# A change to a kernel

A Trainium2 kernel in raw Bass. Each change is traced through the code before it is run; then its result is given, and at the end why.

## The inputs

From the reference program:

~~~python
kernel_name = 'mk_macaron_d1_jaxref_r8_b7d470'
_drawn_inputs = setup_inputs
def setup_inputs(seed: int=0):
    np.random.seed(seed)
    _w = jnp.asarray
    def _L0_attn_setup():
        import jax, jax.numpy as jnp
        import numpy as np
        B, T, C = (4, 512, 128)
        H = 16
        D = C // H
        W_SCALE = 0.02
        key = jax.random.key(seed)
        ks = jax.random.split(key, 9)
        inp = {'x': jax.random.normal(ks[0], (B, T, C), dtype=jnp.float32)}
        for i, nm in enumerate(['q', 'k', 'v', 'o']):
            inp[f'W{nm}'] = jax.random.normal(ks[1 + i], (C, C), dtype=jnp.float32) * W_SCALE
            inp[f'b{nm}'] = jnp.zeros((C,), dtype=jnp.float32)
        return inp
    _L0_attn_in = _L0_attn_setup()
    def _L0_ffn_setup():
        import jax, jax.numpy as jnp
        import numpy as np
        E = 8
        K = 2
        CAP_FACTOR = 1.0
        key = jax.random.key(seed)
        k0, k1, k2, k3 = jax.random.split(key, 4)
        B, S, M, H = (4, 256, 128, 512)
        x = jax.random.normal(k0, (B, S, M), jnp.float32)
        wg = jax.random.normal(k1, (M, E), jnp.float32) * 0.02
        w1 = jax.random.normal(k2, (E, M, H), jnp.float32) * 0.02
        b1 = jnp.zeros((E, H), jnp.float32)
        w2 = jax.random.normal(k3, (E, H, M), jnp.float32) * 0.02
        b2 = jnp.zeros((E, M), jnp.float32)
        return {'x': x, 'wg': wg, 'w1': w1, 'b1': b1, 'w2': w2, 'b2': b2}
    _L0_ffn_in = _L0_ffn_setup()
    _d = {'L0_attn_x': _L0_attn_in['x'], 'L0_attn_Wq': _L0_attn_in['Wq'], 'L0_attn_bq': _L0_attn_in['bq'], 'L0_attn_Wk': _L0_attn_in['Wk'], 'L0_attn_bk': _L0_attn_in['bk'], 'L0_attn_Wv': _L0_attn_in['Wv'], 'L0_attn_bv': _L0_attn_in['bv'], 'L0_attn_Wo': _L0_attn_in['Wo'], 'L0_attn_bo': _L0_attn_in['bo'], 'L0_ffn_wg': _L0_ffn_in['wg'], 'L0_ffn_w1': _L0_ffn_in['w1'], 'L0_ffn_b1': _L0_ffn_in['b1'], 'L0_ffn_w2': _L0_ffn_in['w2'], 'L0_ffn_b2': _L0_ffn_in['b2']}
    _x0 = _d['L0_attn_x']
    _d['L0_attn_x'] = jax.random.normal(jax.random.fold_in(jax.random.key(seed), 1), (8, 512, 128), dtype=_x0.dtype)
    del _x0
    return _d
def setup_inputs(seed=0):
    import zlib
    import numpy as np
    out = dict(_drawn_inputs(seed))
    spreads = {'L0_attn_bq': (0.0, 2.0),
     'L0_attn_bk': (0.0, 2.0),
     'L0_attn_bv': (0.0, 0.369),
     'L0_attn_bo': (0.0, 0.1),
     'L0_ffn_b1': (0.0, 0.381),
     'L0_ffn_b2': (0.0, 0.1)}
    factors = {'L0_attn_Wq': 37.826, 'L0_attn_Wk': 23.844, 'L0_attn_Wv': 8.0}
    for name, (base, spread) in spreads.items():
        noise = np.random.default_rng([zlib.crc32(name.encode()), seed]).standard_normal(out[name].shape)
        drawn = base * np.exp(spread * noise) if base else spread * noise
        out[name] = jnp.asarray(drawn.astype(out[name].dtype))
    for name, factor in factors.items():
        out[name] = (out[name] * factor).astype(out[name].dtype)
    return out
~~~

## The kernel

This version passes the check below. Parts that the changes do not touch are left out, as marked.

~~~python
import concourse.bass as bass
from concourse import mybir
from contextlib import ExitStack
F32 = mybir.dt.float32
F32R = mybir.dt.float32r
BF16 = mybir.dt.bfloat16
I32 = mybir.dt.int32
ALU = mybir.AluOpType
ACT = mybir.ActivationFunctionType
AX = mybir.AxisListType.X
P = 128
NB, SEQ, C = 8, 512, 128
N = NB * SEQ
NT = N // P
GT = SEQ // P
NG = NT // GT
E, K, H = 8, 2, 512
HC = H // P
LD = 13
EARLY = (NG // 2, NG // 2)
XB = 4
RB = 4
CAP = K * N // E
NCH = CAP // P
NSB = E * CAP // 512
HEADS, HD = 16, 8
EPS = 1e-5
FAR = -3e38
RSQRT_SEED = 1597463007.0
NEG_EIGHTH_SEED = RSQRT_SEED - 3 * 2.0 ** 23 - 2.0 ** 31
class Chain:
    def __init__(self, eng, sem):
        self.eng, self.sem, self.n = eng, sem, 0
    def add(self, ins):
        ins.then_inc(self.sem, 1)
        self.n += 1
    def wait(self, n=None):
        self.eng.wait_ge(self.sem, self.n if n is None else n)
    def then(self, ins):
        self.add(ins)
        self.wait()
def finish(steps):
    for _ in steps:
        pass
def macaron(nc, x_in, Wq, bq, Wk, bk, Wv, bv, Wo, bo, wg, w1, b1, w2, b2, out):
    ctx = ExitStack()
    with ctx:
        def sb(name, shape, dt=F32):
            return ctx.enter_context(nc.sbuf_tensor(name, shape, dt))
        def scoped(stage, name, shape, dt=F32):
            return stage.enter_context(nc.sbuf_tensor(name, shape, dt))
        def sem(name):
            return ctx.enter_context(nc.semaphore(name))
        def sems(name, n):
            return [sem(f"{name}{i}") for i in range(n)]
        xf = x_in.rearrange("b s c -> (b s) c")
        of = out.rearrange("b s c -> (b s) c")
        xn_dram = nc.dram_tensor("xn_dram", (N, C), F32, kind="Internal").ap()
        y_dram = nc.dram_tensor("y_dram", (E * CAP, C), F32, kind="Internal").ap()
        def rows(dram, at, tiles=GT):
            return dram[bass.ds(at, tiles * P), :].rearrange("(t p) c -> p t c", p=P)
# ... lines 62 to 76 left out
        WT = sb("WT", [P, 4, C])
# ... lines 78 to 97 left out
        psum = ctx.enter_context(nc.psum_tensor("psum", [P, 8, 512], F32))
# ... lines 99 to 149 left out
        def row_scalars(ch, dve, t0, t1, others=iter(())):
            ts = slice(t0, t1)
            st, v, half, y, a = stats[:, ts], *(nw[:, q, ts] for q in range(4))
            def then(ins):
                ch.add(ins)
                done = ch.n
                next(others, None)
                ch.wait(done)
            ch.wait()
# ... lines 159 to 161 left out
            ch.add(dve.tensor_tensor(a, a, a, ALU.mult))
            then(dve.tensor_scalar(mean[:, ts], half, 0.5, None, ALU.mult))
            then(dve.scalar_tensor_tensor(a, a, C / 4, y, ALU.mult, ALU.add))
            then(dve.tensor_scalar(a, a, 1.0 / C, None, ALU.mult))
            ch.add(dve.tensor_scalar(v, a, EPS, None, ALU.add))
            then(dve.tensor_scalar(half, a, -0.5, -0.5 * EPS, ALU.mult, ALU.add))
            then(dve.tensor_scalar(y.bitcast(I32), v.bitcast(I32), -0.5, RSQRT_SEED, ALU.mult, ALU.add))
# ... lines 169 to 173 left out
        def row_statistics(ch, dve, groups):
            for g in groups:
                dve.wait_ge(x_arrived[g % 4], 16 * (g // 4 + 1))
                for t in range(GT * g, GT * g + GT):
                    ch.add(dve.bn_stats(stats[:, t], x_sb[:, t]))
                    yield
        NBIAS = E * HC + E + 1
        def turn_bank(g):
            return bank[0] if g % 2 == 0 else bank[1]
        def transpose_weights(pe):
            pe.wait_ge(small_in[0], 64)
            for j in range(4):
                nc.tensor.transpose(bank[4][:, j * P:(j + 1) * P], wraw[:, j], ident[:])
            pe.wait_ge(small_in[1], 16 * 6)
            nc.tensor.transpose(bank[5][:, 0:NBIAS], brows[:], ident[0:NBIAS, 0:NBIAS]).then_inc(WT_ps, 1)
        PARTS = (0, NG // 2, NG)
        def logit_bank(g):
            return bank[2] if g < PARTS[1] else bank[6]
        def bias_pairs(dve, ch):
            dve.wait_ge(small_in[1], 16 * 6)
            ch.then(dve.tensor_copy(bhi[:], brow[:]))
            ch.add(dve.tensor_tensor(blo[:], brow[:], bhi[:].bitcast(F32), ALU.subtract))
            ch.then(dve.tensor_scalar(bsum[:], bhi[:].bitcast(F32), part01[:, 0:1], None, ALU.mult))
            ch.then(dve.scalar_tensor_tensor(bpair[:], blo[:].bitcast(F32), part01[:, 1:2], bsum[:], ALU.mult, ALU.add))
        class Route:
# ... lines 199 to 247 left out
            def buffer_free(self, eng, g):
                G = NG * self.f + g
                if g >= XB:
                    eng.wait_ge(xn_stored[g % XB], 16 * (G // XB))
                    eng.wait_ge(turned, G - XB + 1)
            def scalar_norm(self, act, between=lambda g: None):
                f = self.f
                def norm(g):
                    act.wait_ge(rstd_done, 2 * f + (1 if g < EARLY[f] else 2))
                    self.buffer_free(act, g)
                    t = GT * g + GT - 1
                    nc.scalar.activation(self.xns[:, g % XB, GT - 1], x_sb[:, t], ACT.Identity,
                                         bias=nmr[:, t:t + 1], scale=rstd[:, t:t + 1]).then_inc(norm_act, 1)
                def xnT_out(g):
                    act.wait_ge(turned, NG * f + g + 1)
                    if g >= 2:
                        act.wait_ge(logits_done, NG * f + g - 1)
                    nc.scalar.copy(self.xnT[:, g % 2], turn_bank(g)[:]).then_inc(xnT_ready, 1)
                def logT_out(g):
                    act.wait_ge(logits_done, NG * f + g + 1)
                    if g >= 2:
                        act.wait_ge(logits_turned, NG * f + g - 1)
                    nc.scalar.copy(self.logT[:, g % 2], bank[3 + g % 2][0:E]).then_inc(logT_ready, 1)
# ... lines 271 to 280 left out
            def scalar_gate(self, act):
                act.wait_ge(gap_done, self.f + 1)
                nc.scalar.activation(self.e2[:], self.gap[:], ACT.Exp).then_inc(exp_gap, 1)
            def tensor(self, pe):
                f = self.f
                def turn(g):
                    pe.wait_ge(norm_dve, NG * f + g + 1)
                    pe.wait_ge(norm_act, NG * f + g + 1)
                    if g >= 2:
                        pe.wait_ge(xnT_ready, NG * f + g - 1)
                    for t in range(GT):
                        last = nc.tensor.transpose(turn_bank(g)[:, t * P:(t + 1) * P], self.xns[:, g % XB, t], ident[:])
                    last.then_inc(turned, 1)
                def logits(g):
                    pe.wait_ge(xnT_ready, NG * f + g + 1)
                    if g >= 2:
                        pe.wait_ge(logT_ready, NG * f + g - 1)
                    nc.tensor.matmul(bank[3 + g % 2][0:E], wg_sb[:], self.xnT[:, g % 2], start=True, stop=True).then_inc(logits_done, 1)
                def logits_back(g):
                    pe.wait_ge(logT_ready, NG * f + g + 1)
                    for t in range(GT * g, GT * g + GT):
                        last = nc.tensor.transpose(logit_bank(g)[:, t * E:(t + 1) * E], self.logT[:, g % 2, (t % GT) * P:(t % GT + 1) * P], ident[0:E, 0:E])
                    last.then_inc(logits_turned, 1)
# ... lines 304 to 319 left out
                for q in range(4):
                    Q = 4 * f + q
# ... lines 322 to 332 left out
            def gpsimd_columns(self, gp):
                f = self.f
                gp.wait_ge(hi_known, f + 1)
                for k in range(K):
                    mine = self.hi_oh[:, k * NT:(k + 1) * NT]
                    nc.gpsimd.tensor_tensor(mine, mine, token_id[:].unsqueeze(2).to_broadcast([P, NT, NCH]), ALU.mult).then_inc(hi_step, 1)
                gp.wait_ge(hi_step, K * (f + 1))
                for q in range(1, 4):
                    self.expert_columns(gp, q)
            def expert_columns(self, eng, q):
                js = slice(16 * q, 16 * q + 16)
                by_pair = self.choice[:].rearrange("p e k t -> p (k t) e")
                eng.tensor_tensor(self.hi_tok[:, js].rearrange("p j (e h) -> p j e h", e=E),
                                  by_pair[:, js].unsqueeze(3).to_broadcast([P, 16, E, NCH]),
                                  self.hi_oh[:, js].unsqueeze(2).to_broadcast([P, 16, E, NCH]), ALU.mult).then_inc(hi_ready[min(q, 1)], 1)
            def scalar_rows(self, act, ch):
                f = self.f
                act.wait_ge(slots_known, f + 1)
                for q in range(4):
                    Q = 4 * f + q
                    for j in range(16 - LD):
                        at = 16 * q + LD + j
                        ch.add(nc.scalar.activation(self.away[:, q % 2, j], iota_lo[:], ACT.Abs, bias=self.nlof[:, at:at + 1]))
                    ch.wait()
                    if Q >= 2:
                        act.wait_ge(lo_used, Q - 1)
                    nc.scalar.activation(self.lo[:, q % 2, LD:], self.away[:, q % 2], ACT.Relu, bias=1.0, scale=-1.0).then_inc(lo_act, 1)
            def top2(self, dve, ch, part):
                ts = slice(GT * PARTS[part], GT * PARTS[part + 1])
# ... lines 362 to 376 left out
            def vector(self, dve, ch):
# ... lines 378 to 406 left out
                ch.then(dve.tensor_copy(self.at_i[:], self.at[:]))
                ch.then(dve.tensor_scalar(self.at_i[:], self.at_i[:], P - 1, None, ALU.bitwise_and))
                ch.then(dve.tensor_copy(self.lof[:], self.at_i[:]))
                ch.then(dve.tensor_tensor(self.hif[:], self.at[:], self.lof[:], ALU.subtract))
                dve.tensor_scalar(self.nlof[:], self.lof[:], -1.0, None, ALU.mult).then_inc(slots_known, 1)
                dve.tensor_tensor(self.hi_oh[:], self.hif[:].unsqueeze(2).to_broadcast([P, K * NT, NCH]),
                                  iota_hi[:].unsqueeze(1).to_broadcast([P, K * NT, NCH]), ALU.is_equal).then_inc(hi_known, 1)
                for q in range(4):
                    Q = 4 * f + q
# ... lines 416 to 419 left out
                    if q == 0:
                        dve.wait_ge(hi_step, K * f + 1)
                        self.expert_columns(dve, 0)
                ch.then(dve.tensor_scalar(self.valid[:], self.at[:], float(CAP), None, ALU.is_lt))
                ch.then(dve.tensor_tensor(self.slotf[:], self.at[:], self.valid[:], ALU.mult))
                ch.then(dve.tensor_tensor(slot[:].rearrange("p k t -> p (k t)"), self.slotf[:], self.base[:], ALU.add))
                dve.wait_ge(exp_gap, f + 1)
                gf = lambda k: gate[:, k]
                ch.then(dve.tensor_scalar(self.top[:], e2[:], 1.0, None, ALU.add))
                ch.then(dve.reciprocal(gap[:], self.top[:]))
                dve.wait_ge(lo_used, 4 * (f + 1))
# ... lines 431 to 437 left out
        class Experts:
            def __init__(self, f, stage):
                self.f, self.b = f, NSB * f
                new = lambda name, shape, dt=F32: scoped(stage, f"{name}_{f}", shape, dt)
                self.xg = new("xg", [P, 4, GT, C])
                self.xh = new("xh", [P, 2, 512], F32R)
                self.xl = new("xl", [P, 2, 512], F32R)
                self.hf = new("hf", [P, HC, 512])
                self.hh = new("hh", [P, 2, HC, 512], F32R)
                self.hl = new("hl", [P, 2, HC, 512], F32R)
                self.yT = new("yT", [P, 512])
                self.y_sb = new("y_sb", [P, 2, GT, C])
            def schedule(self, eng, step):
                step(0, 0)
                step(0, 1)
                if self.f == 0:
                    for r in range(2, 6):
                        step(0, r)
                with eng.Fori(1 if self.f == 0 else 0, 3) as i:
                    for r in range(2, 6):
                        step(i, r)
                for r in range(2, 6):
                    step(3, r)
            @staticmethod
            def has(i, r, d):
                if isinstance(i, int):
                    return 0 <= 4 * i + r - d < NSB
                return True
            def sync(self, sp):
                def step(i, r):
                    s = 4 * i + r
                    if self.has(i, r, 2):
                        sp.wait_ge(y_ready, self.b + s - 1)
                        sp.dma_start(rows(y_dram, (s - 2) * 512), self.y_sb[:, r % 2]).then_inc(y_stored[r % 2], 16)
                    if r % 2 == 0 and not (isinstance(i, int) and (s < 2 or s + 2 >= NSB)):
                        slot_ = (r // 2 + 1) % 2
                        sp.wait_ge(hl_free, self.b + s)
                        sp.dma_start(wst[slot_][:].bitcast(F32), wres[:, bass.ds(2 * i + r // 2 + 1, 1)].rearrange("p a w n -> p (a w) n").bitcast(F32)).then_inc(w_loaded[slot_], 16)
                        sp.wait_ge(yT_ready, self.b + s)
                        sp.dma_start(bst[slot_][:], bcol[:, bass.ds((2 * i + r // 2 + 1) * (HC + 1), HC + 1)]).then_inc(w_loaded[slot_], 16)
# ... lines 478 to 480 left out
            def gpsimd(self, gp):
                for s in range(NSB):
                    S = self.b + s
                    if S >= 4:
                        gp.wait_ge(xT_ready, S - 3)
                    for t in range(GT):
                        j = GT * s + t
                        gp.indirect_dma_start(out=self.xg[:, s % 4, t], out_offset=None, in_=xn_dram,
                                              in_offset=bass.IndirectOffsetOnAxis(ap=gidx[:, j:j + 1], axis=0)).then_inc(gathered[s % 4], 16)
            def tensor(self, pe):
                f, b = self.f, self.b
                def turn(i, r):
                    pe.wait_ge(gathered[r % 4], 64 * (4 * f + i + r // 4 + 1))
                    if not (isinstance(i, int) and b + 4 * i + r == 0):
                        pe.wait_ge(xl_ready, b + 4 * i + r)
                    for t in range(GT):
                        last = nc.tensor.transpose(bank[0][:, t * P:(t + 1) * P], self.xg[:, r % 4, t], ident[:])
                    last.then_inc(xT_ready, 1)
                def up(i, r, c):
                    w = wst[(r // 2) % 2]
                    s = 4 * i + r
                    if c == 0:
                        pe.wait_ge(xl_ready, b + s + 1)
                        pe.wait_ge(w_loaded[(r // 2) % 2], 32 * (4 * f + i + r // 4 + 1))
                    pe.wait_ge(hf_ready[c], b + s)
                    at = slice(c * P, (c + 1) * P)
                    nc.tensor.matmul(bank[1 + c][:], w[:, 0, at], self.xh[:, r % 2], start=True, stop=False)
                    nc.tensor.matmul(bank[1 + c][:], w[:, 0, at], self.xl[:, r % 2], start=False, stop=False)
                    nc.tensor.matmul(bank[1 + c][:], w[:, 2, at], self.xh[:, r % 2], start=False, stop=True).then_inc(h_ready[c], 1)
# ... lines 510 to 522 left out
                def back(i, r):
                    s = 4 * i + r
                    pe.wait_ge(yT_ready, b + s + 1)
                    pe.wait_ge(y_ready, b + s)
                    for t in range(GT):
                        last = nc.tensor.transpose(bank[6][:, t * P:(t + 1) * P], self.yT[:, t * P:(t + 1) * P], ident[:])
                    last.then_inc(ytr_ready, 1)
                def step(i, r):
                    for c in range(HC):
                        if self.has(i, r, 0):
                            up(i, r, c)
                        if c == 1 and self.has(i, r, 2):
                            back(i, r - 2)
                        if self.has(i, r, 1):
                            down(i, r - 1, c)
                        if c == 0 and self.has(i, r, -1):
                            turn(i, r + 1)
# ... lines 540 to 542 left out
                f, b = self.f, self.b
                def high(i, r):
                    act.wait_ge(xT_ready, b + 4 * i + r + 1)
                    nc.scalar.copy(self.xh[:, r % 2], bank[0][:]).then_inc(xh_ready, 1)
                def step(i, r):
                    s = 4 * i + r
                    if self.has(i, r, 2):
                        act.wait_ge(hl_free, b + s - 1)
                        act.wait_ge(ytr_ready, b + s - 2)
                        nc.scalar.activation(self.yT[:], bank[5 + 2 * (r % 2)][:], ACT.Identity,
                                             bias=bst[(r // 2 + 1) % 2][:, HC:HC + 1]).then_inc(yT_ready, 1)
                    for c in range(HC):
                        if self.has(i, r, 0):
                            act.wait_ge(h_ready[c], b + s + 1)
                            act.wait_ge(hl_ready[c], b + s)
                            bias = bst[(r // 2) % 2][:, c:c + 1]
                            one = nc.scalar.activation(self.hf[:, c], bank[1 + c][:], ACT.Relu, bias=bias)
                            if c == HC - 1:
                                one = nc.scalar.activation(self.hh[:, r % 2, c], bank[1 + c][:], ACT.Relu, bias=bias)
                            one.then_inc(hf_ready[c], 1)
                        if c == 0 and self.has(i, r, -1):
                            high(i, r + 1)
                high(0, 0)
                self.schedule(act, step)
            def vector(self, dve):
                f, b = self.f, self.b
                def low(i, r):
                    dve.wait_ge(xh_ready, b + 4 * i + r + 1)
                    dve.tensor_tensor(self.xl[:, r % 2], bank[0][:], self.xh[:, r % 2].bitcast(F32), ALU.subtract).then_inc(xl_ready, 1)
                def step(i, r):
                    s = 4 * i + r
                    here = self.has(i, r, 0)
                    def h_high(c):
                        dve.wait_ge(hf_ready[c], b + s + 1)
                        dve.tensor_copy(self.hh[:, r % 2, c], self.hf[:, c]).then_inc(hh_ready[c], 1)
                    def h_low(c):
                        if c < HC - 1:
                            dve.wait_ge(hh_ready[c], b + s + 1)
                        else:
                            dve.wait_ge(hf_ready[c], b + s + 1)
                        dve.tensor_tensor(self.hl[:, r % 2, c], self.hf[:, c], self.hh[:, r % 2, c].bitcast(F32), ALU.subtract).then_inc(hl_ready[c], 1)
                    if here:
                        h_high(0)
                    if self.has(i, r, 2):
                        u = r % 2
                        dve.wait_ge(ytr_ready, b + s - 1)
                        dve.wait_ge(y_stored[u], 16 * (8 * f + 2 * i + (r - 2) // 2))
                        dve.tensor_copy(self.y_sb[:, u].rearrange("p t c -> p (t c)"), bank[6][:]).then_inc(y_ready, 1)
                    if here:
                        h_low(0)
                    if self.has(i, r, -1):
                        low(i, r + 1)
                    if here:
                        h_high(1)
                        h_low(1)
                        h_high(2)
                        h_low(2)
                        h_low(3)
                low(0, 0)
                self.schedule(dve, step)
        hl_free = sem("hl_free")
        ones_col = sem("ones_col")
        an_stats = sem("an_stats")
        an_scale = sem("an_scale")
        an_ready = sem("an_ready")
        an_turned = sem("an_turned")
        anT_ready = sem("anT_ready")
        q_ready = sem("q_ready")
        q_split = sem("q_split")
        q_parts = sem("q_parts")
        qT_ready = sem("qT_ready")
        kv_ready = sem("kv_ready")
        k_split = sem("k_split")
        k_parts = sem("k_parts")
        v_copied = sem("v_copied")
        k_rows = sem("k_rows")
        keysum_ready = sem("keysum_ready")
        kv_masked = sem("kv_masked")
        num_ready = sem("num_ready")
        den_step = sem("den_step")
        att_ready = sem("att_ready")
        att_turned = sem("att_turned")
        attT_ready = sem("attT_ready")
        o_ready = sem("o_ready")
        x_summed = sem("x_summed")
        YB = 4
        class Gather:
            def __init__(self, stage, f):
                self.f = f
                self.yg = scoped(stage, f"yg_{f}", [P, YB, K, GT, C])
            def gpsimd(self, gp):
                f = self.f
                for n in range(NG):
                    G = NG * f + n
                    for k in range(K):
                        if G >= YB:
                            gp.wait_ge(yg_used[k], G - YB + 1)
                        for t in range(GT):
                            gp.indirect_dma_start(out=self.yg[:, n % YB, k, t], out_offset=None, in_=y_dram,
                                                  in_offset=bass.IndirectOffsetOnAxis(ap=slot[:, k, GT * n + t:GT * n + t + 1], axis=0)).then_inc(yg_in[k][n % YB], 16)
        class Attention:
            STEPS = NG + 2
            def __init__(self, stage, gather):
                new = lambda name, shape: scoped(stage, name, shape)
                self.yg = gather.yg
                self.an = new("an", [P, 2, GT, C])
                self.anT = new("anT", [P, 2, SEQ])
                self.qe = new("qe", [P, 2, SEQ])
                self.ke = new("ke", [P, 2, GT, C])
                self.qT = new("qT", [P, 2, SEQ])
                self.kk = new("kk", [P, 2, GT, C])
                self.vv = new("vv", [P, 2, GT, C + 1])
                self.kv = new("kv", [P, 2, C + HEADS])
                self.den = new("den", [P, 2, GT, HEADS])
                self.att = new("att", [P, 2, GT, C])
                self.attT = new("attT", [P, 2, SEQ])
                self.sta = new("sta", [P, 2, GT, 6])
                self.agg = new("agg", [P, 2, GT, 2])
                self.nwa = new("nwa", [P, 2, 3, GT])
                self.rsa = new("rsa", [P, 2, 2, GT])
            def tensor(self, pe):
                def turn(n):
                    pe.wait_ge(an_ready, n + 1)
                    if n >= 1:
                        pe.wait_ge(anT_ready, n)
                    for t in range(GT):
                        last = nc.tensor.transpose(bank[0][:, t * P:(t + 1) * P], self.an[:, n % 2, t], ident[:])
                    last.then_inc(an_turned, 1)
                def q(n):
                    pe.wait_ge(anT_ready, n + 1)
                    if n >= 1:
                        pe.wait_ge(qT_ready, n)
                    nc.tensor.matmul(bank[1][:], WT[:, 0], self.anT[:, n % 2], start=True, stop=True).then_inc(q_ready, 1)
                def kv(n):
                    if n >= 1:
                        pe.wait_ge(k_rows, n)
                        pe.wait_ge(v_copied, n)
                    pair = bpair[:, 0:2].rearrange("a w c -> a (w c)").unsqueeze(1).to_broadcast([2, 2, 2 * C])
                    for b in range(2):
                        nc.tensor.matmul(bank[2 + b].rearrange("p (t c) -> p t c", t=2), ones2[:], pair, start=True, stop=False)
                        for t in (2 * b, 2 * b + 1):
                            last = nc.tensor.matmul(bank[2 + b][:, t % 2 * 256:t % 2 * 256 + 256], self.anT[:, n % 2, t * P:(t + 1) * P],
                                                    WT[:, 1:3].rearrange("p w c -> p (w c)"), start=False, stop=(t % 2 == 1))
                    last.then_inc(kv_ready, 1)
                def keysum(n):
                    pe.wait_ge(k_rows, n + 1)
                    pe.wait_ge(v_copied, n + 1)
                    if n == 0:
                        pe.wait_ge(ones_col, 1)
                    else:
                        pe.wait_ge(att_ready, n)
                    for t in range(GT):
                        last = nc.tensor.matmul(bank[4][:, 0:C + 1], self.kk[:, n % 2, t], self.vv[:, n % 2, t], start=(t == 0), stop=(t == GT - 1))
                    last.then_inc(keysum_ready, 1)
                def query(n):
                    pe.wait_ge(kv_masked, 2 * n + 2)
                    pe.wait_ge(qT_ready, n + 1)
                    for t in range(GT):
                        last = nc.tensor.matmul(answers[:, t, 0:C + HEADS], self.qT[:, n % 2, t * P:(t + 1) * P], self.kv[:, n % 2], start=True, stop=True)
                    last.then_inc(num_ready, 1)
                def turn_out(n):
                    pe.wait_ge(att_ready, n + 1)
                    if n >= 1:
                        pe.wait_ge(attT_ready, n)
                    for t in range(GT):
                        last = nc.tensor.transpose(bank[6][:, t * P:(t + 1) * P], self.att[:, n % 2, t], ident[:])
                    last.then_inc(att_turned, 1)
                def project(n):
                    if n >= 1:
                        pe.wait_ge(x_summed, n)
                    nc.tensor.matmul(bank[7].rearrange("p (t c) -> p t c", c=C), ones2[:], bpair[:, 2].unsqueeze(1).to_broadcast([2, GT, C]), start=True, stop=False)
                    pe.wait_ge(attT_ready, n + 1)
                    for t in range(GT):
                        at = slice(t * P, (t + 1) * P)
                        last = nc.tensor.matmul(bank[7][:, at], self.attT[:, n % 2, at], WT[:, 3], start=False, stop=(t == GT - 1))
                    last.then_inc(o_ready, 1)
                for s in range(self.STEPS):
                    front, middle, late = s < NG, 1 <= s <= NG, 2 <= s <= NG + 1
                    if late:
                        turn_out(s - 2)
                    if middle:
                        keysum(s - 1)
                    if late:
                        project(s - 2)
                    if middle:
                        query(s - 1)
                    if front:
                        turn(s)
                        q(s)
                        kv(s)
            def scalar(self, act):
                def norm(n):
                    act.wait_ge(an_scale, n + 1)
                    if n >= 2:
                        act.wait_ge(an_turned, n - 1)
                    for t in range(GT):
                        last = nc.scalar.activation(self.an[:, n % 2, t], x_sb[:, GT * n + t], ACT.Identity,
                                                    bias=self.rsa[:, n % 2, 1, t:t + 1], scale=self.rsa[:, n % 2, 0, t:t + 1])
                    last.then_inc(an_ready, 1)
                def anT_out(n):
                    act.wait_ge(an_turned, n + 1)
                    if n >= 2:
                        act.wait_ge(kv_ready, n - 1)
                    nc.scalar.copy(self.anT[:, n % 2], bank[0][:]).then_inc(anT_ready, 1)
                def q_act(n):
                    u = n % 2
                    act.wait_ge(q_ready, n + 1)
                    if n >= 2:
                        act.wait_ge(qT_ready, n - 1)
                    nc.scalar.activation(self.qe[:, u], bank[1][:], ACT.Relu, bias=nbq[:], scale=-1.0).then_inc(q_split, 1)
                    act.wait_ge(q_split, n + 1)
                    nc.scalar.activation(self.qe[:, u], self.qe[:, u], ACT.Exp, scale=-1.0).then_inc(q_parts, 1)
                def k_act(n):
                    u = n % 2
                    act.wait_ge(kv_ready, n + 1)
                    if n >= 2:
                        act.wait_ge(k_rows, n - 1)
                        act.wait_ge(keysum_ready, n - 1)
                    nc.scalar.activation(self.ke[:, u], keys_values[:, :, 0], ACT.Relu, scale=-1.0).then_inc(k_split, 1)
                    nc.scalar.copy(self.vv[:, u, :, 0:C], keys_values[:, :, 1]).then_inc(v_copied, 1)
                    act.wait_ge(k_split, n + 1)
                    nc.scalar.activation(self.ke[:, u], self.ke[:, u], ACT.Exp, scale=-1.0).then_inc(k_parts, 1)
                def attT_out(n):
                    act.wait_ge(att_turned, n + 1)
                    if n >= 2:
                        act.wait_ge(o_ready, n - 1)
                    nc.scalar.copy(self.attT[:, n % 2], bank[6][:]).then_inc(attT_ready, 1)
                for s in range(self.STEPS):
                    if 1 <= s <= NG:
                        q_act(s - 1)
                        k_act(s - 1)
                    if 2 <= s <= NG + 1:
                        attT_out(s - 2)
                    if s < NG:
                        norm(s)
                        anT_out(s)
            def vector(self, dve, ch):
                def add_rows(n, k):
                    dve.wait_ge(yg_in[k][n % YB], 64 * (n // YB + 1))
                    if k == 1:
                        dve.wait_ge(yg_used[0], n + 1)
                    for t in range(GT):
                        at = GT * n + t
                        last = dve.scalar_tensor_tensor(x_sb[:, at], self.yg[:, n % YB, k, t], gate[:, k, at:at + 1], x_sb[:, at], ALU.mult, ALU.add)
                    last.then_inc(yg_used[k], 1)
                def an_statistics(n):
                    dve.wait_ge(yg_used[1], n + 1)
                    if n >= 2:
                        dve.wait_ge(an_ready, n - 1)
                    for t in range(GT):
                        last = dve.bn_stats(self.sta[:, n % 2, t], x_sb[:, GT * n + t])
                    last.then_inc(an_stats, 1)
                def scale_steps(n):
                    u = n % 2
                    v, y, a = (self.nwa[:, u, q] for q in range(3))
                    dve.wait_ge(an_stats, n + 1)
                    for t in range(GT):
                        ch.add(dve.bn_aggr(self.agg[:, u, t], self.sta[:, u, t]))
                    done = ch.n
                    yield
                    ch.wait(done)
                    ch.add(dve.tensor_scalar(v, self.agg[:, u, :, 1], EPS, None, ALU.add))
                    done = ch.n
                    yield
                    ch.wait(done)
                    ch.add(dve.tensor_scalar(y.bitcast(I32), v.bitcast(I32), -0.5, NEG_EIGHTH_SEED, ALU.mult, ALU.add))
                    done = ch.n
                    yield
                    for square in (64.0, 16.0, 4.0):
                        ch.wait(done)
                        ch.add(dve.scalar_tensor_tensor(a, y, square, y, ALU.mult, ALU.mult))
                        done = ch.n
                        yield
                        ch.wait(done)
                        ch.add(dve.tensor_tensor(a, a, v, ALU.mult))
                        done = ch.n
                        yield
                        ch.wait(done)
                        to = self.rsa[:, u, 0] if square == 4.0 else y
                        ch.add(dve.scalar_tensor_tensor(to, a, -3.0, y, ALU.add, ALU.mult))
                        done = ch.n
                        yield
                    ch.wait(done)
                    dve.scalar_tensor_tensor(self.rsa[:, u, 1], self.agg[:, u, :, 0], -1.0, self.rsa[:, u, 0], ALU.mult, ALU.mult).then_inc(an_scale, 1)
                    yield
                def k_sum(n):
                    dve.wait_ge(k_parts, n + 1)
                    dve.wait_ge(v_copied, n + 1)
                    if n >= 2:
                        dve.wait_ge(keysum_ready, n - 1)
                    dve.scalar_tensor_tensor(self.kk[:, n % 2], keys_values[:, :, 0], 1.0, self.ke[:, n % 2], ALU.add, ALU.max).then_inc(k_rows, 1)
                def q_sum(n):
                    dve.wait_ge(q_parts, n + 1)
                    if n >= 2:
                        dve.wait_ge(num_ready, n - 1)
                    dve.scalar_tensor_tensor(self.qT[:, n % 2], bank[1][:], bq1[:], self.qe[:, n % 2], ALU.add, ALU.max).then_inc(qT_ready, 1)
                def kv_mask(n):
                    u = n % 2
                    dve.wait_ge(keysum_ready, n + 1)
                    if n >= 2:
                        dve.wait_ge(num_ready, n - 1)
                    dve.tensor_tensor(self.kv[:, u, 0:C], bank[4][:, 0:C], block_mask[:], ALU.mult).then_inc(kv_masked, 1)
                    dve.tensor_tensor(self.kv[:, u, C:C + HEADS], head_mask[:], bank[4][:, C:C + 1].to_broadcast([P, HEADS]), ALU.mult).then_inc(kv_masked, 1)
                def den_max(n):
                    dve.wait_ge(num_ready, n + 1)
                    dve.tensor_scalar(self.den[:, n % 2], answers[:, :, C:C + HEADS], 1e-6, None, ALU.max).then_inc(den_step, 1)
                def den_inverse(n):
                    dve.wait_ge(den_step, 2 * n + 1)
                    dve.reciprocal(self.den[:, n % 2], self.den[:, n % 2]).then_inc(den_step, 1)
                def divide(n):
                    u = n % 2
                    dve.wait_ge(den_step, 2 * n + 2)
                    if n >= 2:
                        dve.wait_ge(att_turned, n - 1)
                    dve.tensor_tensor(self.att[:, u].rearrange("p t (h d) -> p t h d", d=HD), answers[:, :, 0:C].rearrange("p t (h d) -> p t h d", d=HD),
                                      self.den[:, u].unsqueeze(3).to_broadcast([P, GT, HEADS, HD]), ALU.mult).then_inc(att_ready, 1)
                def residual(n):
                    dve.wait_ge(o_ready, n + 1)
                    xb = x_sb[:, GT * n:GT * n + GT]
                    dve.tensor_tensor(xb, bank[7].rearrange("p (t c) -> p t c", c=C), xb, ALU.add).then_inc(x_summed, 1)
                def statistics(n):
                    dve.wait_ge(x_summed, n + 1)
                    for t in range(GT * n, GT * n + GT):
                        ch.add(dve.bn_stats(stats[:, t], x_sb[:, t]))
                add_rows(0, 0)
                for s in range(self.STEPS):
                    front, middle, late = s < NG, 1 <= s <= NG, 2 <= s <= NG + 1
                    scale = iter(())
                    if front:
                        add_rows(s, 1)
                        an_statistics(s)
                        scale = scale_steps(s)
                    next(scale, None)
                    if late:
                        den_max(s - 2)
                        next(scale, None)
                        den_inverse(s - 2)
                        next(scale, None)
                        divide(s - 2)
                        next(scale, None)
                    if middle:
                        q_sum(s - 1)
                        next(scale, None)
                    if s == NG + 1:
                        row_scalars(ch, dve, 0, GT * EARLY[1])
                    finish(scale)
                    if middle:
                        k_sum(s - 1)
                        kv_mask(s - 1)
                    if s + 1 < NG:
                        add_rows(s + 1, 0)
                    if late:
                        residual(s - 2)
                        statistics(s - 2)
        chain = [None]
        def dve_chain(dve):
            if chain[0] is None:
                chain[0] = Chain(dve, dve_step)
            chain[0].eng = dve
            return chain[0]
        act_steps = [None]
        def act_chain(act):
            if act_steps[0] is None:
                act_steps[0] = Chain(act, act_step)
            act_steps[0].eng = act
            return act_steps[0]
        with ExitStack() as stage, nc.Block() as block:
            route = Route(0, stage)
            wexp_raw = scoped(stage, "wexp_raw", [P, RB, 2, H])
            wraw = scoped(stage, "wraw", [P, 4, C])
            brows = scoped(stage, "brows", [NBIAS, P])
            def load_expert(eng, e):
                eng.dma_start(wexp_raw[:, e % RB, 0], w1[e]).then_inc(exp_raw_in[e], 16)
                eng.dma_start(wexp_raw[:, e % RB, 1].rearrange("p (c m) -> p c m", m=C), w2[e].rearrange("(c p) m -> p c m", p=P)).then_inc(exp_raw_in[e], 16)
            @block.sync
            def _(sp):
                for g in range(NG):
                    if g >= 4:
                        sp.wait_ge(x_arrived[g % 4], 16)
                    sp.dma_start(x_sb[:, g * GT:(g + 1) * GT, :], rows(xf, g * SEQ)).then_inc(x_arrived[g % 4], 16)
                for e in range(RB):
                    load_expert(sp, e)
                route.sync(sp)
            @block.gpsimd
            def _(gp):
                ch = Chain(gp, const_chain)
                ch.add(nc.gpsimd.memset(ident[:], 0.0))
                ch.add(nc.gpsimd.memset(tri[:], 1.0))
                ch.add(nc.gpsimd.memset(head_mask[:], 1.0))
                ch.add(nc.gpsimd.memset(ones_row[:], 1.0))
                ch.add(nc.gpsimd.memset(part01[:], 0.0))
                ch.add(nc.gpsimd.memset(ones_bf[:], 1.0))
                ch.then(nc.gpsimd.memset(carry[:], 1.0))
                fl = dict(allow_small_or_imprecise_dtypes=True)
                ch.add(nc.gpsimd.affine_select(out=ident[:], in_=ident[:], compare_op=ALU.not_equal, fill=1.0, base=0, pattern=[[-1, P]], channel_multiplier=1))
                ch.add(nc.gpsimd.affine_select(out=tri[:], in_=tri[:], compare_op=ALU.is_ge, fill=0.0, base=0, pattern=[[1, P]], channel_multiplier=-1))
                ch.add(nc.gpsimd.affine_select(out=part01[:], in_=part01[:], compare_op=ALU.not_equal, fill=1.0, base=0, pattern=[[-1, 2]], channel_multiplier=1))
                ch.add(nc.gpsimd.memset(carry[:, :, 0:1], 0.0))
                ch.then(nc.gpsimd.affine_select(out=head_mask[:], in_=head_mask[:], compare_op=ALU.is_ge, fill=0.0, base=0, pattern=[[-HD, HEADS]], channel_multiplier=1))
                ch.then(nc.gpsimd.affine_select(out=head_mask[:], in_=head_mask[:], compare_op=ALU.is_ge, fill=0.0, base=HD - 1, pattern=[[HD, HEADS]], channel_multiplier=-1))
                ch.add(nc.gpsimd.tensor_copy(block_mask[:].rearrange("p (h d) -> p h d", d=HD), head_mask[:].unsqueeze(2).to_broadcast([P, HEADS, HD])))
                ch.add(nc.gpsimd.iota(iota_lo[:], pattern=[[1, P]], base=0, channel_multiplier=0, **fl))
                ch.add(nc.gpsimd.iota(prefer[:], pattern=[[-1, E]], base=E, channel_multiplier=0, **fl))
                ch.add(nc.gpsimd.iota(iota_hi[:], pattern=[[P, NCH]], base=0, channel_multiplier=0, **fl))
                ch.add(nc.gpsimd.iota(expert_base[:], pattern=[[CAP, E]], base=0, channel_multiplier=0, **fl))
                ch.then(nc.gpsimd.iota(token_id[:], pattern=[[P, NT]], base=0, channel_multiplier=1, **fl))
                nc.gpsimd.tensor_copy(ones2[:], ones_row[:]).then_inc(consts, 1)
                for j, W in enumerate((Wq, Wk, Wv, Wo)):
                    gp.dma_start(wraw[:, j], W).then_inc(small_in[0], 16)
                gp.dma_start(brows[0:E * HC], b1.rearrange("e (c p) -> (e c) p", p=P)).then_inc(small_in[1], 16)
                gp.dma_start(brows[E * HC:E * HC + E], b2).then_inc(small_in[1], 16)
                gp.dma_start(brows[NBIAS - 1:NBIAS], bq.rearrange("(a n) -> a n", a=1)).then_inc(small_in[1], 16)
                for j, bias in enumerate((bk, bv, bo)):
                    gp.dma_start(brow[:, j], bias.rearrange("(a n) -> a n", a=1).to_broadcast([2, C])).then_inc(small_in[1], 16)
                for e in range(E):
                    if e == E - 2:
                        route.gpsimd_columns(gp)
                    gp.wait_ge(exp_hi, e + 1)
                    nc.gpsimd.tensor_tensor(wres[:, e, 2:4], wexp_raw[:, e % RB], wres[:, e, 0:2].bitcast(F32), ALU.subtract).then_inc(exp_lo, 1)
            @block.scalar
            def _(act):
                act.dma_start(wg_sb[:], wg).then_inc(small_in[2], 16)
                def high_part(e):
                    act.wait_ge(exp_raw_in[e], 32)
                    nc.scalar.copy(wres[:, e, 0:2], wexp_raw[:, e % RB]).then_inc(exp_hi, 1)
                route.scalar_norm(act, lambda g: high_part(g - 1) if 1 <= g <= RB else None)
                act.wait_ge(WT_ps, 1)
                nc.scalar.copy(WT[:].rearrange("p w c -> p (w c)"), bank[4][:]).then_inc(WT_sb, 1)
                by_expert = bcol[:, 0:E * (HC + 1)].rearrange("p (e c) -> p e c", c=HC + 1)
                nc.scalar.copy(by_expert[:, :, 0:HC], bank[5][:, 0:E * HC].rearrange("p (e c) -> p e c", c=HC))
                nc.scalar.copy(by_expert[:, :, HC], bank[5][:, E * HC:E * HC + E])
                nc.scalar.activation(bq1[:], bank[5][:, NBIAS - 1:NBIAS], ACT.Identity, bias=1.0)
                nc.scalar.mul(nbq[:], bank[5][:, NBIAS - 1:NBIAS], -1.0).then_inc(WT_sb, 1)
                for e in range(RB, E):
                    high_part(e)
                route.scalar_gate(act)
                route.scalar_rows(act, act_chain(act))
            @block.tensor
            def _(pe):
                pe.wait_ge(consts, 1)
                pe.wait_ge(small_in[2], 16)
                route.tensor(pe)
            @block.vector
            def _(dve):
                ch = dve_chain(dve)
                finish(row_statistics(ch, dve, range(EARLY[0])))
                late = row_statistics(ch, dve, range(EARLY[0], NG))
                row_scalars(ch, dve, 0, GT * EARLY[0], late)
                finish(late)
                route.vector(dve, ch)
        def experts_block(f):
            with ExitStack() as stage, nc.Block() as block:
                experts = Experts(f, stage)
                @block.sync
                def _(sp):
                    experts.sync(sp)
                @block.gpsimd
                def _(gp):
                    experts.gpsimd(gp)
                @block.tensor
                def _(pe):
                    experts.tensor(pe)
                @block.scalar
                def _(act):
                    experts.scalar(act)
                @block.vector
                def _(dve):
                    experts.vector(dve)
        experts_block(0)
        with ExitStack() as stage, nc.Block() as block:
            gather = Gather(stage, 0)
            attention = Attention(stage, gather)
            @block.gpsimd
            def _(gp):
                nc.gpsimd.memset(attention.vv[:, :, :, C:C + 1], 1.0).then_inc(ones_col, 1)
                gather.gpsimd(gp)
            @block.tensor
            def _(pe):
                attention.tensor(pe)
            @block.scalar
            def _(act):
                attention.scalar(act)
            @block.vector
            def _(dve):
                attention.vector(dve, dve_chain(dve))
        with ExitStack() as stage, nc.Block() as block:
            route = Route(1, stage)
            @block.sync
            def _(sp):
                route.sync(sp)
            @block.scalar
            def _(act):
                route.scalar_norm(act)
                route.scalar_gate(act)
                route.scalar_rows(act, act_chain(act))
            @block.gpsimd
            def _(gp):
                route.gpsimd_columns(gp)
            @block.tensor
            def _(pe):
                route.tensor(pe)
            @block.vector
            def _(dve):
                route.vector(dve, dve_chain(dve))
        experts_block(1)
        with ExitStack() as stage, nc.Block() as block:
            gather = Gather(stage, 1)
            last = scoped(stage, "last", [P, 2, GT, C])
            @block.gpsimd
            def _(gp):
                gather.gpsimd(gp)
            @block.vector
            def _(dve):
                for n in range(NG):
                    u = n % 2
                    for k in range(K):
                        dve.wait_ge(yg_in[k][n % YB], 64 * ((NG + n) // YB + 1))
                        if k == 1:
                            dve.wait_ge(yg_used[0], NG + n + 1)
                        elif n >= 2:
                            dve.wait_ge(out_stored[u], 16 * (n // 2))
                        for t in range(GT):
                            at = GT * n + t
                            one = dve.scalar_tensor_tensor(last[:, u, t], gather.yg[:, n % YB, k, t], gate[:, k, at:at + 1],
                                                           x_sb[:, at] if k == 0 else last[:, u, t], ALU.mult, ALU.add)
                        one.then_inc(yg_used[k], 1)
            @block.sync
            def _(sp):
                for n in range(NG):
                    sp.wait_ge(yg_used[1], NG + n + 1)
                    sp.dma_start(rows(of, n * SEQ), last[:, n % 2]).then_inc(out_stored[n % 2], 16)
                for u in range(2):
                    sp.wait_ge(out_stored[u], 16 * NG // 2)
_INS = ["L0_attn_x", "L0_attn_Wq", "L0_attn_bq", "L0_attn_Wk", "L0_attn_bk", "L0_attn_Wv", "L0_attn_bv", "L0_attn_Wo",
        "L0_attn_bo", "L0_ffn_wg", "L0_ffn_w1", "L0_ffn_b1", "L0_ffn_w2", "L0_ffn_b2"]
_OUTS = [((8, 512, 128), "float32")]
def kernel(**inputs):
# ... lines 1080 to 1085 left out
    for name in _INS:
        a = _np.ascontiguousarray(inputs[name])
        arrays[f"in_{name}"] = a
        args.append(nc.dram_tensor(f"in_{name}", a.shape, _mybir.dt.from_np(a.dtype), kind="ExternalInput").ap())
    for i, (shape, dtype) in enumerate(_OUTS):
        args.append(nc.dram_tensor(f"out_{i}", shape, _mybir.dt.from_np(_np.dtype(dtype)), kind="ExternalOutput").ap())
# ... lines 1092 to 1095 left out
~~~

## The check

Each version is built for the chip and then run in the instruction-level simulator with its race detector on. The run must end, and the outputs must be finite and agree with the reference within bounds. A version can fail by a data race, a semaphore race, a deadlock, NaN or inf, wrong values, a read of memory that it has not written, or a refusal by the build. The simulator fills memory that was never written with NaN and refuses most reads of bytes that still belong to an earlier tile.

## Change 1, to the kernel above

~~~diff
--- before.py
+++ after.py
@@ -874,11 +874,7 @@
                         scale = scale_steps(s)
                     next(scale, None)
                     if late:
-                        den_max(s - 2)
-                        next(scale, None)
-                        den_inverse(s - 2)
-                        next(scale, None)
-                        divide(s - 2)
+                        residual(s - 2)
                         next(scale, None)
                     if middle:
                         q_sum(s - 1)
@@ -892,8 +888,11 @@
                     if s + 1 < NG:
                         add_rows(s + 1, 0)
                     if late:
-                        residual(s - 2)
                         statistics(s - 2)
+                    if middle:
+                        den_max(s - 1)
+                        den_inverse(s - 1)
+                        divide(s - 1)
         chain = [None]
         def dve_chain(dve):
             if chain[0] is None:
~~~

### Trace

1. The hunks.
 - Hunk 1, vector step `s`, `late`: `den_max(s - 2)`, `den_inverse(s - 2)`, `divide(s - 2)` and two `next(scale, None)` calls go; `residual(s - 2)` takes their place. It touches `bank[7]`, `x_sb`, `o_ready`, `x_summed`.
 - Hunk 2, end of step `s`: `residual(s - 2)` goes and `statistics(s - 2)` stays. Under `middle`, `den_max(s - 1)`, `den_inverse(s - 1)`, `divide(s - 1)` come last, touching `answers`, `den`, `att`, `num_ready`, `den_step`, `att_turned`, `att_ready`.

2. New vector order for `s`: `add_rows(s,1)`, `an_statistics(s)`, first scale step, `residual(s-2)`, `q_sum(s-1)`, rest of scale, `k_sum(s-1)`, `kv_mask(s-1)`, `add_rows(s+1,0)`, `statistics(s-2)`, then `den_max`, `den_inverse`, `divide` of `s-1`. The tensor order is printed and unchanged: `turn_out(s-2)`, `keysum(s-1)`, `project(s-2)`, `query(s-1)`, `turn(s)`, `q(s)`, `kv(s)`.

3. Trip s=0. The vector engine runs `add_rows(0,1)`, `an_statistics(0)`, the scale steps (`an_scale` 1) and `add_rows(1,0)`. Scalar runs `norm(0)` and `anT_out(0)`; tensor runs `turn(0)`, `q(0)`, `kv(0)`. Nothing moved is active, so the trip completes.

4. Trip s=1, the moved divide. `residual` is not active. `q_sum(0)` needs `q_parts` 1, from `q_act(0)` in scalar step 1, fed by `q_ready` 1. `k_sum(0)` needs `k_parts` 1 and `v_copied` 1, from `k_act(0)`, and raises `k_rows` to 1. `keysum(0)` then passes on `k_rows` 1, `v_copied` 1, `ones_col` 1, and `kv_mask(0)` raises `kv_masked` to 2. Does `den_max(0)` wait on something behind it? It needs `num_ready` 1 from `query(0)`, whose `kv_masked` 2 and `qT_ready` 1 are both already issued. `den_step` goes 1, 2, and `divide(0)` sets `att_ready` 1. Closed.

5. Rest of tensor step 1: `turn(1)` needs `an_ready` 2, from `norm(1)` after `an_scale` 2, which vector step 1 supplied at `finish(scale)`. `q(1)` needs `qT_ready` 1 and `kv(1)` needs `k_rows` 1; both hold. Tensor reaches step 2 with `k_rows` at 1.

6. Trip s=2, the moved residual. Vector `residual(0)` starts with `dve.wait_ge(o_ready, n + 1)`, that is `o_ready` >= 1. The only increment is `last.then_inc(o_ready, 1)` in `project(0)`, tensor step 2. Is that reachable? Tensor first runs `turn_out(0)`, which passes on `att_ready` 1. Next is `keysum(1)`, whose first line is `pe.wait_ge(k_rows, n + 1)`, so `k_rows` >= 2.

7. Who raises `k_rows` to 2? Only `k_sum` carries `.then_inc(k_rows, 1)`, and the second one is `k_sum(1)`. In vector step 2 it stands after `residual(0)` and `q_sum(1)`. The Trainium skill's page on the big picture gives every engine its own instruction stream and program counter, synchronised only by semaphores; a vector stream stopped at its wait cannot reach `k_sum(1)`. Tensor likewise stays before `project(0)` while `keysum(1)` waits.
 The cycle: `residual(0)` -> `o_ready` 1 -> `project(0)` -> behind `keysum(1)` -> `k_rows` 2 -> `k_sum(1)` -> behind `residual(0)`.

8. Could other engines break it? Scalar in step 2 runs `q_act(1)`, `k_act(1)` (`k_rows` 1 suffices), then `attT_out(0)`; none of them raises `k_rows` or `o_ready`. The old placement had `residual(s - 2)` after `k_sum(s - 1)`, so this wait had its supplier ahead of it. The cycle stands on every schedule.

9. Remaining places. Is the earlier `divide` overwritten by the next query? `keysum(n)` still waits `att_ready` n before `query(n)`, which closes it. Reuse of `att` half `u` is guarded by `att_turned` n-1, raised in tensor step n; that supplier also lies ahead. Dropping `next` calls loses no scale step, since `finish(scale)` drains the generator. `statistics(n)` keeps its `x_summed` wait. Line s=NG+1 has no `keysum`, so it would not block, but it is never reached. The omitted part of `row_scalars` plays no part in this block before the stop.

10. Weighing. The operands are unchanged, so no build-rule or space question arises, and no race precedes s=2. The crossed waits of vector and tensor in step 2 are certain and come first: the forecast is a deadlock in the attention block, with `o_ready` at 0 and `k_rows` at 1.

Verdict before the run: it deadlocks (chance of passing: 2 in 100).

### Result

The version deadlocked.

~~~text
DeadlockException: Deadlock detected!
simulate(): machine quiescent with 17 timeline(s) still parked — deadlock:
  core 0 I-2399: parked on SemWait { wait: SyncWait { sync_type: semaphore, id: 186, ant_name: Some("yg_used0"), wait_mode: sem_ge_imm, wait_value: Some(4), wait_reg: None }, receive_overhead_ns: 8 }
  core 0 I-2475: parked on SemWait { wait: SyncWait { sync_type: semaphore, id: 205, ant_name: Some("k_rows"), wait_mode: sem_ge_imm, wait_value: Some(2), wait_reg: None }, receive_overhead_ns: 12 }
  core 0 I-2800: parked on SemWait { wait: SyncWait { sync_type: semaphore, id: 193, ant_name: Some("an_scale"), wait_mode: sem_ge_imm, wait_value: Some(3), wait_reg: None }, receive_overhead_ns: 4 }
  core 0 I-3074: parked on SemWait { wait: SyncWait { sync_type: semaphore, id: 213, ant_name: Some("o_ready"), wait_mode: sem_ge_imm, wait_value: Some(1), wait_reg: None }, receive_overhead_ns: 7 }
[cut]
~~~

## Trying a fix

Steps 6 and 7 found it: I-3074 at `o_ready` 1 is `residual(0)`, and I-2475 at `k_rows` 2 is `keysum(1)`, standing before `project(0)`. Issuing `project` ahead of `keysum` breaks the cycle and keeps the early residual; moving `residual` back would undo it.

~~~diff
--- before.py
+++ after.py
@@ -721,9 +721,8 @@
                     if late:
                         turn_out(s - 2)
-                    if middle:
-                        keysum(s - 1)
                     if late:
                         project(s - 2)
                     if middle:
+                        keysum(s - 1)
                         query(s - 1)
                     if front:
~~~

`project(s - 2)` now needs `x_summed` s-2 and `attT_ready` s-1. The former comes from vector step s-1; the latter follows `turn_out(s - 2)`, with `q_act` and `k_act` already supplied. Thus `residual(s - 2)` can pass before `k_sum(s - 1)`. `keysum` still waits for the earlier divide, and bank 7 keeps its `x_summed` guard. The left-out definition of `answers`, likely banks 4 and 5, leaves a small risk. Chance of passing: 92 in 100.

The patched version passed the check.

The run confirms that `project(s - 2)` ahead of `keysum(s - 1)` cures the deadlock with both moves of the change kept; the patched version was not run on a chip. It gives up an overlap: `keysum(s - 1)` now also stands behind the `attT_ready` wait, hence behind `attT_out(s - 2)`. The forecast's banks for `answers` are a guess at a left-out line, and the cure does not rest on them. No other printed place needs mending.

## Why change 1 failed

The rule is from the code, with the skill page on the big picture: each engine follows its own instruction stream and meets the others only through semaphores. A wait therefore needs its supplier, and every wait standing before that supplier, to be free of work behind the first wait.

In the starting kernel `residual(s - 2)` stood after `k_sum(s - 1)`, which protected the same tensor order. A chip would hang on the failing version too (not run).

The trace in hindsight. The forecast was right. Steps 6 and 7 decided it, and the result confirms both values. In step 8, "`k_act(1)` (`k_rows` 1 suffices)" holds through `kv(1)`: `k_act(1)` has no `k_rows` wait of its own, since that wait is under `if n >= 2`; its first wait is `kv_ready` 2, met by `kv(1)`, which itself waits for `k_rows` 1. The conclusion there stands, and I-2800 on `an_scale` 3 agrees that scalar got past `attT_out(0)`. Step 9 set aside the omitted part of `row_scalars`; the stop at s=2 precedes its only call in this block, and the patched version passed with that call reached.

To carry over. When a consumer is moved earlier in one engine's stream, follow its wait to the producer and check every wait standing before that producer on the other engine: none may need, directly or through a further engine, an increment the first engine now issues after the moved call.
